# A change to a kernel

A Trainium2 kernel in Tile for eight cores. Each change is traced through the code before it is run; then its result is given, and at the end why.

## The inputs

From the reference program:

~~~python
kernel_name = 'mk_adaln_d1_jaxref_r8_2fb08e'
~~~

The reference program's inputs, by name, type and shape, before any split over the cores:

~~~text
L0_attn_x: bfloat16 [8, 1024, 128]
L0_attn_enc_q: bfloat16 [8, 128, 16]
L0_attn_enc_v: bfloat16 [8, 128, 16]
L0_attn_metric_w1: bfloat16 [128, 64]
L0_attn_metric_b1: bfloat16 [64]
L0_attn_metric_w2: bfloat16 [64, 128]
L0_attn_metric_b2: bfloat16 [128]
L0_attn_base_metric: bfloat16 [8, 16]
L0_attn_hebb_U: bfloat16 [8, 16, 4]
L0_attn_hebb_V: bfloat16 [8, 4, 16]
L0_attn_decoder: bfloat16 [128, 128]
L0_ffn_Wr: bfloat16 [8, 128]
L0_ffn_A: bfloat16 [8, 64, 128]
L0_ffn_Bw: bfloat16 [8, 128, 64]
L0_c: bfloat16 [8, 128]
L0_wmod: bfloat16 [128, 768]
~~~

## The kernel

This version passes the check below. Parts that the changes do not touch are left out, as marked.

~~~python
from contextlib import ExitStack
import numpy as np
import concourse.bass as bass
from concourse import mybir
D = mybir.dt
A = mybir.AluOpType
F = mybir.ActivationFunctionType
X = mybir.AxisListType.X
NH, HD, T, DM = 8, 16, 1024, 128
BIG = 60000.0
SC = 0.25
CHUNKS = ((0, 1, 2), (3,))
def input_shard_spec():
    s = ("core_a", "core_b", "hbm")
    return {"L0_attn_x": (s, None, None), "L0_c": (s, None)}
def _tables():
    p = np.arange(128)
    cols, parts = {}, []
    off = 0
    def add(name, arr):
        nonlocal off
        arr = np.asarray(arr, dtype=np.float64)
        cols[name] = (off, arr.shape[1])
        parts.append(arr)
        off += arr.shape[1]
# ... lines 26 to 29 left out
    add("mask", np.tile(np.concatenate([prev, np.zeros((128, 32)), cur], 1), (1, 4)))
# ... lines 31 to 56 left out
def _layers():
    for p in (1, 2, 4, 8, 16):
        k = p
        while k >= 1:
            yield p, k
            k //= 2
def kernel(tc, ins, outs):
    nc = tc.nc
    V, S, G, P = nc.vector, nc.scalar, nc.gpsimd, nc.tensor
    f16, f32, bf = D.float16, D.float32, D.bfloat16
    out = outs[0]
    big, cols, sm = _tables()
    NB = big.shape[1]
    big_d = nc.inline_tensor(big)
    id_d = nc.inline_tensor(np.eye(128).astype(np.float16))
    sm_d = nc.inline_tensor(sm)
    x_d, c_d = ins["L0_attn_x"], ins["L0_c"]
    LNEXP = "natural_log_exp_and_others"
    with ExitStack() as es:
        sb = es.enter_context(tc.sbuf_pool(name="sb", bufs=1))
        pp = ExitStack()
        ps = pp.enter_context(tc.tile_pool(name="ps", bufs=8, space=bass.MemoryType.PSUM, reuse_waits="tile"))
        def bank(dt=f32, name="bk"):
            return ps.tile([128, 512 if dt == f32 else 1024], dt, name=name, tag="bk")
        def tl(shape, dt, name, **kw):
            return sb.tile(shape, dt, name=name, **kw)
        x8 = tl([128, 8, 128], bf, "x8")
        xa = x_d[0, :, :].rearrange("(b p) d -> p b d", p=128)
        nc.sync.dma_start(out=x8[:, 0:2, :], in_=xa[:, 0:2])
        ccol = tl([128, 1], bf, "ccol")
        nc.scalar.dma_start(out=ccol[:], in_=c_d[:, :].rearrange("a d -> d a"))
        nc.scalar.dma_start(out=x8[:, 2:4, :], in_=xa[:, 2:4])
        S.preload_act_table_set(LNEXP)
        ident_t = tl([128, 128], f16, "ident")
        nc.sync.dma_start(out=ident_t[:], in_=id_d[:, :])
        nc.sync.dma_start(out=x8[:, 4:6, :], in_=xa[:, 4:6])
        nc.sync.dma_start(out=x8[:, 6:8, :], in_=xa[:, 6:8])
        wmod = tl([128, 768], bf, "wmod")
        nc.sync.dma_start(out=wmod[:, 0:256], in_=ins["L0_wmod"][:, 0:256])
        wq = tl([128, NH, HD], bf, "wq")
        nc.sync.dma_start(out=wq[:], in_=ins["L0_attn_enc_q"][:, :, :].rearrange("h d e -> d h e"))
        cs = tl([128, 16], f32, "cs")
        nc.sync.dma_start(out=cs[:], in_=sm_d[:, :])
        nc.sync.dma_start(out=wmod[:, 256:768], in_=ins["L0_wmod"][:, 256:768])
        w1 = tl([128, 64], bf, "w1")
        nc.sync.dma_start(out=w1[:], in_=ins["L0_attn_metric_w1"][:, :])
        b1 = tl([64, 1], bf, "b1")
        nc.sync.dma_start(out=b1[:], in_=ins["L0_attn_metric_b1"][:].rearrange("(p o) -> p o", o=1))
        w2 = tl([64, 128], bf, "w2")
        nc.sync.dma_start(out=w2[:], in_=ins["L0_attn_metric_w2"][:, :])
        b2r = tl([1, 128], bf, "b2r")
        nc.sync.dma_start(out=b2r[:], in_=ins["L0_attn_metric_b2"][:].rearrange("(o n) -> o n", o=1))
        bmr = tl([1, NH, HD], bf, "bmr")
        nc.sync.dma_start(out=bmr[:], in_=ins["L0_attn_base_metric"][:, :].rearrange("(o h) e -> o h e", o=1))
        cb = tl([128, NB], f16, "cb")
        nc.sync.dma_start(out=cb[:], in_=big_d[:, :])
        wv = tl([128, NH, HD], bf, "wv")
        nc.sync.dma_start(out=wv[:], in_=ins["L0_attn_enc_v"][:, :, :].rearrange("h d e -> d h e"))
        dec = tl([128, 128], bf, "dec")
        nc.sync.dma_start(out=dec[:], in_=ins["L0_attn_decoder"][:, :])
        xb = tl([128, 8, 128], bf, "xb")
        nc.sync.dma_start(out=xb[:].rearrange("p (u k) d -> p u (k d)", k=2), in_=x_d[0, :, :].rearrange("(u p k) d -> p u (k d)", p=128, k=2))
        hu = tl([128, 4], bf, "hu")
        nc.sync.dma_start(out=hu[:], in_=ins["L0_attn_hebb_U"][:, :, :].rearrange("h d k -> (h d) k"))
        hv = tl([32, 16], bf, "hv")
        nc.sync.dma_start(out=hv[:], in_=ins["L0_attn_hebb_V"][:, :, :].rearrange("h k e -> (h k) e"))
        wr = tl([8, 128], bf, "wr")
        nc.sync.dma_start(out=wr[:], in_=ins["L0_ffn_Wr"][:, :])
        fa = tl([128, 4, 128], bf, "fa")
        nc.sync.dma_start(out=fa[:], in_=ins["L0_ffn_A"][:, :, :].rearrange("(j e) r h -> (e r) j h", j=4))
        fb = tl([128, 8, 64], bf, "fb")
        nc.sync.dma_start(out=fb[:], in_=ins["L0_ffn_Bw"][:, :, :].rearrange("e h r -> h e r"))
        def cst(name):
            o, n = cols[name]
            return cb[:, o:o + n]
        ident = ident_t[:]
        FT = tl([128, 8, 2, 4, 32], f16, "FT")
        wvec = tl([128, 1], f16, "wvec")
# ... lines 135 to 145 left out
        vp = tl([128, 32, NH, 32], f16, "vp")
        ET = mybir.EngineType
        b1f = tl([64, 1], f32, "b1f")
        b2s = tl([1, 128], f32, "b2s")
        bb = tl([1, 2, 128], f16, "bb")
# ... lines 151 to 162 left out
        st = tl([128, 8, 6], f32, "st")
        mv = tl([128, 8, 2], f32, "mv")
        lv = tl([128, 8], f32, "lv")
        rstd = tl([128, 8], f32, "rstd")
        xT = tl([128, 8, 128], bf, "xT")
        xn = tl([128, 8, 128], f16, "xn")
        hT = tl([128, 64 + T], f16, "hT")
        qt = tl([128, 8, 128], f16, "qt")
        qtm = tl([128, 4, 128], f16, "qtm")
        xc = tl([128, 8, 128], f16, "xc")
        modp = bank(name="modp")
        def bs(k):
            V.bn_stats(st[:, k, :], x8[:, k, :])
        def ba(k):
            V.bn_aggr(mv[:, k, :], st[:, k, :])
        def mkxn(E_, k):
            E_.tensor_scalar(xn[:, k, :], x8[:, k, :], mv[:, k, 0:1], rstd[:, k:k + 1], A.subtract, A.mult)
        G.tensor_copy(wvec[:, 0:1], cs[:, 3:4])
        G.tensor_copy(b1f[:], b1[:])
        G.tensor_scalar(b2s[:], bmr[:].rearrange("o h e -> o (h e)"), 10.0, None, A.mult)
        G.tensor_tensor(b2s[:], b2s[:], b2r[:], A.add)
        G.tensor_copy(bb[:, 0, :], b2s[:])
        bbi = G.tensor_tensor(bb[:, 1, :], b2s[:], bb[:, 0, :], A.subtract)
        warm = bank(name="warm")
        sbk = {}
        with tc.manual_schedule(engines={ET.DVE, ET.PE, ET.Activation, ET.Pool}):
            S.activation(ec[:], ccol[:], F.Exp, scale=-1.0)
            bs(0)
            bs(1)
            ba(0)
            V.tensor_scalar(ec[:], ec[:], 1.0, None, A.add)
            ba(1)
            V.reciprocal(ec[:], ec[:])
            V.tensor_scalar(cen[:], ident, -1.0 / 128, None, A.add)
            xps = []
            for hf in range(2):
                xp_ = bank(name="xp_")
                xps.append(xp_)
                for k in range(4 * hf, 4 * hf + 4):
                    P.matmul(xp_[:, 128 * (k % 4):128 * (k % 4) + 128], lhsT=x8[:, k, :], rhs=ident, start=True, stop=True)
                S.activation(xT[:, 4 * hf:4 * hf + 4, :], xp_[:].rearrange("p (k n) -> p k n", k=4), F.Copy)
                if hf == 0:
                    V.tensor_tensor(scol[:], ec[:], ccol[:], A.mult)
                    bs(2)
                    bs(3)
                    ba(2)
                    ba(3)
            for j in range(2):
                P.matmul(modp[:, j:j + 1], lhsT=wmod[:, 128 * j:128 * j + 128], rhs=scol[:], start=True, stop=True)
            bs(4)
            bs(5)
            V.tensor_scalar(m1[:, 0:1], modp[:, 1:2], 1.0, None, A.add)
            V.tensor_copy(mcol[:, 0:2], modp[:, 0:2])
            V.tensor_copy(sa16[:], modp[:, 0:1])
            V.tensor_scalar(wq1[:], wqf, ca1, None, A.mult)
            ba(4)
            ba(5)
            bs(6)
            wqp = bank(name="wqp")
            P.matmul(wqp[:, 0:128], lhsT=cen[:], rhs=wq1[:], start=True, stop=True)
            P.matmul(wqp[:, 128:256], lhsT=sa16[:].to_broadcast([128, 128]), rhs=wqf, start=True, stop=True)
            S.activation(wqc[:], wqp[:, 0:128], F.Copy)
            S.activation(qrow[:], wqp[:, 128:256], F.Copy)
            bs(7)
            ba(6)
            ba(7)
            S.activation(lv[:], mv[:, :, 1], F.Ln, bias=cs[:, 1:2])
            S.activation(rstd[:], lv[:], F.Exp, scale=-0.5)
            pts = []
            for j in range(2):
                pts.append(bank(name="pt"))
                for k in range(4):
                    P.matmul(pts[j][:, 128 * k:128 * k + 128], lhsT=xT[:, 4 * j + k, :], rhs=wqc[:], start=True, stop=True)
            for k in range(4):
                V.scalar_tensor_tensor(qt[:, k, :], pts[0][:, 128 * k:128 * k + 128], rstd[:, k:k + 1], qrow[:], A.mult, A.add)
                S.activation(qtm[:, k, :], pts[1][:, 128 * k:128 * k + 128], F.Copy, scale=rstd[:, 4 + k:5 + k])
            S.preload_act_table_set("gelu_and_others")
            V.tensor_scalar(qt[:, 0:4, :], qt[:, 0:4, :], 0.0, None, A.max)
            V.tensor_tensor(qt[:, 4:8, :], qtm[:], qrow[:].unsqueeze(1).to_broadcast([128, 4, 128]), A.add)
            V.tensor_scalar(qt[:, 4:8, :], qt[:, 4:8, :], 0.0, None, A.max)
            zp = bank(name="zp")
            for k in range(8):
                P.matmul(zp[:, 0:1], lhsT=qt[:, k, :], rhs=wvec[:], start=(k == 0), stop=(k == 7))
# ... lines 246 to 248 left out
            gel = tl([64, 1], f16, "gel")
            S.activation(gel[:], zp[0:64, 1:2], F.Gelu, bias=b1f[:])
            S.preload_act_table_set(LNEXP)
            mp = bank(name="mp")
            for j in range(2):
                P.matmul(mp[:, 0:128], lhsT=ones1[:], rhs=bb[:, j, :], start=(j == 0), stop=False)
            P.matmul(mp[:, 0:128], lhsT=gel[:].to_broadcast([64, 128]), rhs=w2[:], start=False, stop=True)
            for j in range(2, 6):
                P.matmul(modp[:, j:j + 1], lhsT=wmod[:, 128 * j:128 * j + 128], rhs=scol[:], start=True, stop=True)
            for k in range(3):
                mkxn(V, k)
            V.tensor_copy(mcol[:, 2:6], modp[:, 2:6])
            V.tensor_scalar(m1[:, 1:2], mcol[:, 4:5], 1.0, None, A.add)
            ua = tl([128, 128], f32, "ua")
            mps = tl([128, 128], f32, "mps")
            u0 = tl([128, 128], f32, "u0")
            V.tensor_copy(mps[:], mp[:, 0:128])
            V.scalar_tensor_tensor(ua[:], mps[:], -1.0, mps[:], A.mult, A.min)
            V.tensor_scalar(u0[:], mps[:], 0.1, 0.0, A.mult, A.max)
            S.activation(ua[:], ua[:], F.Exp, scale=0.1)
            S.activation(ua[:], ua[:], F.Ln, bias=1.0)
            V.tensor_tensor(ua[:], ua[:], u0[:], A.add)
            S.activation(ua[:], ua[:], F.Ln, scale=SC * SC)
            srow = tl([128, 128], f16, "srow")
            srow_ins = S.activation(srow[:], ua[:], F.Exp, scale=0.5)
            def vpz(g):
                G.memset(vp[:, g:g + 8].rearrange("p b h e -> p (b h e)").bitcast(f32), 0.0)
            vpz(0)
            for k in range(3, 8):
                mkxn(G, k)
            ub = tl([128, 8, 4], f16, "ub")
            G.tensor_tensor(ub[:], hu[:].unsqueeze(1).to_broadcast([128, 8, 4]), cst("m32").rearrange("p (h k) -> p h k", h=8), A.mult)
            g2 = mcol[:, 2:6:3]
            gsg = tl([128, 2], f32, "gsg")
            gab = tl([128, 2], f32, "gab")
# ... lines 284 to 290 left out
            G.tensor_tensor(gcol[:], gsg[:], gab[:], A.mult)
            cps = tl([128, 130], f16, "cps")
            G.tensor_scalar(cps[:, 0:128], cst("cent"), cb1, None, A.mult)
            G.tensor_copy(cps[:, 128:129], mcol[:, 3:4])
            for g in range(8, 32, 8):
                vpz(g)
            for k in range(8):
                G.tensor_scalar(xc[:, k, :], x8[:, k, :], mv[:, k, 0:1], None, A.subtract)
            for hq in range(4):
                sbk[0, hq] = bank(name="sp_")
                P.matmul(sbk[0, hq][:, 0:384], lhsT=ident, rhs=cst("mask"), start=True, stop=False, skip_group_check=True)
            for _ in range(8):
                P.matmul(warm[:], lhsT=ident, rhs=qt[:, 0:4, :].rearrange("p k n -> p (k n)"), start=True, stop=True)
# ... lines 304 to 310 left out
        def fmul(a, n):
            bs = slice(a, a + n)
            fq = FT[:, bs].rearrange("p b t q e -> p b (t q) e")
            V.tensor_tensor(fq[:, :, :, 0:16], qt[:, bs, :].rearrange("p b (h e) -> p b h e", e=16), srow[:].rearrange("p (h e) -> p h e", e=16).unsqueeze(1).to_broadcast([128, n, 8, 16]), A.mult)
            S.activation(sq[:, bs], fq[:, :, :, 0:16], F.Square)
        def fred(a, n):
            bs = slice(a, a + n)
            V.tensor_reduce(nn[:, bs], sq[:, bs], X, A.add)
        def fhl(j):
            js = slice(4 * j, 4 * j + 4)
            fq = FT[:, js].rearrange("p b t q e -> p b (t q) e")
            nb_ = nn[:, js].unsqueeze(3).to_broadcast([128, 4, 8, 2])
            V.tensor_copy(fq[:, :, :, 16:20:2], nb_)
            V.tensor_tensor(fq[:, :, :, 17:20:2], nb_, fq[:, :, :, 16:20:2], A.subtract)
        def ftr(u):
            fps[u] = [bank(f16, name="fp") for _ in range(2 if u == 0 else 1)]
            for f_ in fps[u]:
                for b in range(2):
                    for t in range(2):
                        P.transpose(f_[:, 256 * t + 128 * b:256 * t + 128 * b + 128], FT[:, 2 * u + b, t].rearrange("p q e -> p (q e)"), ident)
        def fev(u, kind):
            fv = fps[u][-1 if kind else 0][:, 0:512].rearrange("p (t n) -> p t n", t=2)
            o = 256 * u
            dst = lt[:, :, o:o + 256] if kind else ft[:, :, 64 + o:320 + o]
            sc_, bi_ = cs[:, 4 + 2 * kind:5 + 2 * kind], cs[:, 5 + 2 * kind:6 + 2 * kind]
            if u == 3 or (u == 0 and kind):
                S.activation(dst, fv, F.Identity, bias=bi_, scale=sc_)
            else:
                V.tensor_scalar(dst, fv, sc_, bi_, A.mult, A.add)
        R = [16 * len(c) for c in CHUNKS]
        K = [tl([128, 96, R[c]], f16, f"K{c}") for c in range(2)]
        EE = [tl([128, 96, R[c]], f16, f"EE{c}") for c in range(2)]
        nbuf = [[tl([128, 64, R[c]], f16, f"n{c}{i}") for i in range(2)] for c in range(2)]
        def layer(c, li, rs, src, dst, defer=False):
            ops = []
            def tt(o, a, b, op):
                ops.append(lambda: V.tensor_tensor(o, a, b, op))
            def cp(o, a):
                ops.append(lambda: V.tensor_copy(o, a))
            emit_layer(c, li, rs, src, dst, tt, cp)
            if not defer:
                for f in ops:
                    f()
            return ops
        def emit_layer(c, li, rs, src, dst, tt, cp):
            p, k = LAY[li]
            s_, d_ = src[:, 0:64, rs], dst[:, 0:64, rs]
            if k == p:
# ... lines 359 to 367 left out
            def fl(ap):
                if len(ap.shape) == 5:
                    return ap.rearrange("p b m k r -> p b m (k r)") if rs == slice(0, R[c]) else ap
                return ap.rearrange("p b k r -> p b (k r)") if rs == slice(0, R[c]) else ap
            for a_, b_, x_, y_ in prs:
                tt(fl(x_), fl(a_), fl(b_), A.min)
                tt(fl(y_), fl(a_), fl(b_), A.max)
            if k != p:
                n = 2 * p // k
                se = src[:, 0:64, :].rearrange("p (b n k) r -> p b n (k r)", n=n, k=k)
                de = dst[:, 0:64, :].rearrange("p (b n k) r -> p b n (k r)", n=n, k=k)
                cp(de[:, :, 0::n - 1], se[:, :, 0::n - 1])
        LAY = list(_layers())
        def kmin(c, rs):
            V.tensor_tensor(K[c][:, 0:32, rs], K[c][:, 0:32, rs], K[c][:, 64:96, rs], A.min)
        def scores(c, ul):
            u = CHUNKS[c][ul]
            bks = [sbk[u, hq] if (u, hq) in sbk else bank(name="sp_") for hq in range(4)]
            for hq in range(4):
                if (u, hq) in sbk:
                    continue
                P.matmul(bks[hq][:, 0:384], lhsT=ident, rhs=cst("mask"), start=True, stop=False, skip_group_check=True)
            for t in range(2):
                for bpl in range(2):
                    for s in range(4):
                        for hq in range(4):
                            pr = slice(32 * hq, 32 * hq + 32)
                            g = 8 * u + 4 * bpl + s
                            o = 96 * (2 * t + bpl)
                            P.matmul(bks[hq][32 * s:32 * s + 32, o:o + 96], lhsT=lt[pr, t, 32 * g:32 * g + 32], rhs=ft[pr, t, 32 * g:32 * g + 96], start=False, stop=True, skip_group_check=True)
            return bks
        def sevac(c, ul, bks, hqs, E_):
            rs = slice(16 * ul, 16 * ul + 16)
            kv = K[c][:, :, rs].rearrange("p c (b t q) -> p q t b c", t=2, q=4)
            for hq in hqs:
                src = bks[hq][:, 0:384].rearrange("p (t b c) -> p t b c", t=2, b=2)
                if E_ is S:
                    last = S.activation(kv[:, hq], src, F.Relu)
                else:
                    last = V.tensor_scalar(kv[:, hq], src, 0.0, None, A.max)
            return last
        def first(ul):
            rs = slice(16 * ul, 16 * ul + 16)
            kmin(0, rs)
            layer(0, 0, rs, K[0], nbuf[0][0])
        with tc.issue_after(srow_ins.ins), tc.manual_schedule(engines={ET.DVE, ET.PE, ET.Activation}):
# ... lines 414 to 424 left out
            fhl(1)
            V.tensor_copy(ft[:, :, 0:64], ft[:, :, 64:65].to_broadcast([128, 2, 64]))
            b0 = scores(0, 0)
            fev(1, 0)
# ... lines 429 to 436 left out
            first(0)
            b2_ = scores(0, 2)
            sevac(0, 2, b2_, range(4), S)
            first(1)
            fev(3, 0)
            fev(3, 1)
            first(2)
            b3_ = scores(1, 0)
            last = sevac(1, 0, b3_, range(4), S)
        def expop(c, ul):
            rs = slice(16 * ul, 16 * ul + 16)
            d = tl([128, 64, 16], f32, "dd", tag="dd", bufs=2)
            yield S.activation(d[:], K[c][:, 0:64, rs], F.Ln, bias=cs[:, 0:1], scale=1.0 / (SC * SC))
            yield S.activation(d[:], d[:], F.Exp, scale=0.5)
            S.activation(EE[c][:, 0:64, rs], d[:], F.Exp, scale=-1.0)
            G.tensor_tensor(EE[c][:, 64:96, rs], EE[c][:, 0:32, rs], cst("mc").unsqueeze(2).to_broadcast([128, 32, 16]), A.mult)
            yield G.tensor_tensor(EE[c][:, 0:32, rs], EE[c][:, 0:32, rs], EE[c][:, 64:96, rs], A.subtract)
        hb_ = {}
        def pieces1():
            for hf in range(2):
                tp = bank(f16, name="tp")
                for k in range(4):
                    P.transpose(tp[:, 128 * k:128 * k + 128], xn[:, 4 * hf + k, :], ident)
                S.activation(hT[:, 64 + 512 * hf:64 + 512 * hf + 512], tp[:, 0:512], F.Identity, bias=mcol[:, 0:1], scale=ca1)
                if hf == 0:
                    G.tensor_copy(hT[:, 0:64], hT[:, 64:65].to_broadcast([128, 64]))
                yield
            for hf in range(2):
                tp = bank(f16, name="tp")
                for k in range(4):
                    P.transpose(tp[:, 128 * k:128 * k + 128], qt[:, 4 * hf + k, :], ident)
                S.activation(qc[:, 512 * hf:512 * hf + 512], tp[:, 0:512], F.Copy)
                yield
            for gq in range(8):
                pv = bank(name="pv")
                for b in range(4):
                    g = 4 * gq + b
                    P.matmul(pv[0:96, 128 * b:128 * b + 128], lhsT=hT[:, 32 * g:32 * g + 96], rhs=wvf, start=True, stop=True)
                vv = vp[0:96, 4 * gq:4 * gq + 4].rearrange("p b (a two) (x e) -> p (b a) (two x) e", two=2, x=2)[:, :, 0:4:3, :]
                S.activation(vv, pv[0:96, :].rearrange("p (ba two e) -> p ba two e", two=2, e=16), F.Relu)
                yield
            qs = tl([128, T], f16, "qs")
            nqt = bank(name="nqt")
            for j in range(2):
                S.activation(qs[:, 512 * j:512 * j + 512], qc[:, 512 * j:512 * j + 512], F.Square, scale=1.0 / 16)
                for b in range(4 * j, 4 * j + 4):
                    P.matmul(nqt[:, 8 * b:8 * b + 8], lhsT=qs[:, 128 * b:128 * b + 128], rhs=cst("h8"), start=True, stop=True)
                yield
            nqs = tl([128, 64], f32, "nqs")
            S.activation(nqs[:], nqt[:, 0:64], F.Copy)
            rqe = tl([128, 64], f32, "rqe")
            S.activation(rqe[:], nqt[:, 0:64], F.Ln, bias=cs[:, 2:3], scale=256.0)
            S.activation(rqe[:], rqe[:], F.Exp, scale=-0.5)
            G.tensor_scalar(nqs[:], nqs[:], 0.04 / 256, 0.1, A.is_gt, A.mult)
            rqt = tl([128, 8, 8], f16, "rqt")
            G.tensor_tensor(rqt[:].rearrange("p b h -> p (b h)"), rqe[:], nqs[:], A.mult)
            qsc = tl([128, 8, 8, 16], f16, "qsc")
            for j in range(2):
                js = slice(4 * j, 4 * j + 4)
                G.tensor_tensor(qsc[:, js], qt[:, js, :].rearrange("p b (h e) -> p b h e", e=16), rqt[:, js].unsqueeze(3).to_broadcast([128, 4, 8, 16]), A.mult)
            yield
            pb = bank(name="pb")
            fbv = fb[:].rearrange("h (j e) r -> h j (e r)", j=4)
            for j in range(4):
                P.matmul(pb[:, 128 * j:128 * j + 128], lhsT=fbv[:, j, :], rhs=ident, start=True, stop=True)
            S.activation(bt[:], pb[:].rearrange("p (j d) -> p j d", j=4), F.Copy)
            yield
            pa = bank(name="pa")
            for j in range(4):
                P.matmul(pa[:, 128 * j:128 * j + 128], lhsT=fa[:, j, :], rhs=ident, start=True, stop=True)
            S.activation(at[:], pa[:].rearrange("p (j d) -> p j d", j=4), F.Copy)
            yield
            for j in range(4):
                pj = bank(name="pj")
                P.matmul(pj[:, 0:129], lhsT=at[:, j, :], rhs=cps[:, 0:129], start=True, stop=True)
                S.activation(ap_[:, j, 0:129], pj[:, 0:129], F.Copy)
            yield
            qsT = tl([128, T], f16, "qsT")
            for hf in range(2):
                tp = bank(f16, name="tp")
                for k in range(4):
                    P.transpose(tp[:, 128 * k:128 * k + 128], qsc[:, 4 * hf + k].rearrange("p h e -> p (h e)"), ident)
                S.activation(qsT[:, 512 * hf:512 * hf + 512], tp[:, 0:512], F.Copy)
            for j in range(2):
                sl = slice(512 * j, 512 * j + 512)
                hh = bank(name="hh")
                P.matmul(hh[:], lhsT=hm[:].rearrange("p h e -> p (h e)"), rhs=qsT[:, sl], start=True, stop=True)
                S.activation(gt[:, sl], hh[:], F.Copy)
            yield
            for ul in (1, 2, 0):
                yield from expop(0, ul)
        def pieces2():
            yield from expop(1, 0)
        at = tl([128, 4, 128], f16, "at")
        bt = tl([128, 4, 128], f16, "bt")
        ap_ = tl([128, 4, 130], f16, "ap_")
        ut = tl([32, 128], f16, "ut")
        hm0 = tl([128, 16], f32, "hm0")
# ... lines 535 to 547 left out
        x0 = tl([128, 1], f16, "x0")
        x0s = tl([128, 1], bf, "x0s")
        rs0 = tl([1, 1], f32, "rs0")
        l1 = tl([1, 8], f32, "l1")
        pq1 = pieces1()
        def fill(n=1, it=None):
            for _ in range(n):
                next(it or pq1, None)
        def gates1():
# ... lines 557 to 586 left out
            P.matmul(v0p[:, 3:4], lhsT=hm[:].rearrange("p h e -> p (h e)"), rhs=q0[:, 1:2], start=True, stop=True)
            S.activation(n0[:, 2:3], v0p[:, 2:3], F.Ln, bias=cs[:, 2:3], scale=256.0)
            S.activation(n0[:, 0:2], v0p[:, 2:4], F.Copy)
            S.activation(n0[:, 2:3], n0[:, 2:3], F.Exp, scale=-0.5)
            G.tensor_scalar(n0[:, 0:1], n0[:, 0:1], 0.04 / 256, 0.1, A.is_gt, A.mult)
            G.tensor_tensor(n0[:, 0:1], n0[:, 0:1], n0[:, 1:2], A.mult)
            G.tensor_tensor(n0[:, 0:1], n0[:, 0:1], n0[:, 2:3], A.mult)
            G.tensor_tensor(n0[:, 0:1], n0[:, 0:1], q0[:, 0:1], A.add)
            G.tensor_tensor(o0[:], n0[:, 0:1], q0[:, 1:2], A.mult)
            fill(3)
            P.matmul(v0p[:, 4:5], lhsT=decp[:], rhs=o0[:], start=True, stop=False)
            P.matmul(v0p[:, 4:5], lhsT=xc[:, 0, :], rhs=ident[:, 0:1], start=False, stop=True)
            S.activation(x0s[:], v0p[:, 4:5], F.Square)
            S.activation(x0[:], v0p[:, 4:5], F.Copy)
            fill(1)
            lg = bank(name="lg")
            P.matmul(lg[0:1, 8:9], lhsT=x0s[:], rhs=onesb[:], start=True, stop=True)
            P.matmul(lg[0:1, 0:8], lhsT=x0[:], rhs=wrp[:], start=True, stop=True)
            S.activation(rs0[:], lg[0:1, 8:9], F.Ln, bias=cs[0:1, 1:2], scale=1.0 / 128)
            fill(1)
            S.activation(rs0[:], rs0[:], F.Exp, scale=-0.5)
            S.activation(l1[:], lg[0:1, 0:8], F.Copy, scale=rs0[:])
            G.tensor_tensor(l1[:], l1[:], sbwr[:], A.add)
            fill(8)
        def gates():
            m8 = tl([1, 8], f32, "m8")
            V.max(m8[:], l1[:])
            msk = tl([1, 8], f32, "msk")
            G.tensor_scalar(msk[:], l1[:], m8[:, 1:2], None, A.is_ge)
            ls = tl([1, 8], f32, "ls")
            G.tensor_scalar(ls[:], l1[:], m8[:, 0:1], None, A.subtract)
            S.activation(ls[:], ls[:], F.Exp)
            fill(1)
            ex = tl([1, 8], f32, "ex")
            G.tensor_tensor(ex[:], ls[:], msk[:], A.mult)
            sm1 = tl([1, 1], f32, "sm1")
            ej = tl([1, 8], f32, "ej")
            S.activation(ej[:], ex[:], F.Copy, accum_out=sm1[:])
            fill(1)
            S.activation(sm1[:], sm1[:], F.Ln)
            S.activation(sm1[:], sm1[:], F.Exp, scale=-1.0)
            gv = tl([1, 8], f16, "gv")
            S.activation(gv[:], ex[:], F.Copy, scale=sm1[:])
            fill(1)
            gp = bank(name="gp")
            for j in range(2):
                P.matmul(gp[:, 0:4], lhsT=hsel[:, j, :], rhs=gv[:, j:8:2], start=(j == 0), stop=(j == 1))
            gc = tl([128, 4], f32, "gc")
            S.activation(gc[:], gp[:, 0:4], F.Copy)
            btg = tl([128, 4, 128], f16, "btg")
            for j in range(4):
                S.activation(btg[:, j, :], bt[:, j, :], F.Copy, scale=gc[:, j:j + 1])
            fill(1)
            m2p = bank(name="m2p")
            for j in range(4):
                P.matmul(m2p[:, 0:128], lhsT=ap_[:, j, 0:128], rhs=btg[:, j, :], start=(j == 0), stop=False)
            P.matmul(m2p[:, 0:128], lhsT=cps[:, 0:128], rhs=ident, start=False, stop=True)
            k2p = bank(name="k2p")
            for j in range(4):
                P.matmul(k2p[0:1, 0:128], lhsT=ap_[:, j, 128:129], rhs=btg[:, j, :], start=(j == 0), stop=False)
            P.matmul(k2p[0:1, 0:128], lhsT=cps[:, 128:129], rhs=ident, start=False, stop=True)
            k2 = tl([1, 128], f16, "k2")
            m2f = tl([128, 128], f32, "m2f")
            S.activation(m2f[:], m2p[:, 0:128], F.Copy)
            G.tensor_tensor(m2c[:], m2f[:], gb_r, A.mult)
            S.activation(k2[:], k2p[0:1, 0:128], F.Copy)
            P.matmul(k2p[:, 128:256], lhsT=ones1[:], rhs=k2[:], start=True, stop=True)
            k2b = tl([128, 128], f32, "k2b")
            fill(1)
            S.activation(k2b[:], k2p[:, 128:256], F.Copy)
            G.tensor_tensor(k2b[:], k2b[:], gb_r, A.mult)
            for j in range(2):
                G.tensor_tensor(xk[:, 4 * j:4 * j + 4, :], xb[:, 4 * j:4 * j + 4, :], k2b[:].unsqueeze(1).to_broadcast([128, 4, 128]), A.add)
        m2c = tl([128, 128], f16, "m2c")
        xk = tl([128, 8, 128], f16, "xk")
        oT = tl([128, T], f16, "oT")
        ob = tl([128, 4, 2, 128], bf, "ob")
        W = [tl([128, R[c] // 4, 96, 4], f16, f"W{c}") for c in range(2)]
        thr = [tl([128, R[c]], f16, f"thr{c}") for c in range(2)]
        def net(c):
            Rr = R[c]
            ops = []
            cur, bi = K[c], 0
            for li, (p, k) in enumerate(LAY):
                dst = nbuf[c][bi]
                bi ^= 1
                if not (li == 0 and c == 0):
                    ops += layer(c, li, slice(0, Rr), cur, dst, True)
                cur = dst
            f0 = nbuf[c][bi]
            ops.append(lambda: V.tensor_tensor(f0[:, 0:32, :], cur[:, 0:32, :], cur[:, 32:64, :][:, ::-1, :], A.min))
            ops.append(lambda: V.tensor_tensor(f0[:, 32:48, :], f0[:, 0:16, :], f0[:, 16:32, :], A.max))
            ops.append(lambda: V.tensor_tensor(f0[:, 48:56, :], f0[:, 32:40, :], f0[:, 40:48, :], A.max))
            ops.append(lambda: V.tensor_reduce(thr[c][:], f0[:, 48:56, :].rearrange("p c r -> p r c"), X, A.max))
            ops.append(lambda: V.tensor_tensor(cur[:], K[c][:, 0:64, :], thr[c][:].unsqueeze(1).to_broadcast([128, 64, Rr]), A.is_le))
            return ops, cur
        def wmul(E_, c, M, rs):
            def b4(ap):
                return ap.rearrange("p c (b r) -> p c b r", r=4)
            wv_ = W[c][:, rs.start // 4:rs.stop // 4].rearrange("p b c r -> p c b r")
            E_.tensor_tensor(wv_[:, 0:64], b4(M[:, :, rs]), b4(EE[c][:, 0:64, rs]), A.mult)
            E_.tensor_tensor(wv_[:, 64:96], b4(M[:, 0:32, rs]), b4(EE[c][:, 64:96, rs]), A.mult)
        def ties(M):
            ct = tl([128, 32, 8], f16, "ct")
            mr = M[:, :, 0:8]
            G.tensor_tensor(ct[:], mr[:, 0:32], mr[:, 32:64], A.add)
            n = 16
            while n:
                G.tensor_tensor(ct[:, 0:n], ct[:, 0:n], ct[:, n:2 * n], A.add)
                n //= 2
            eq = tl([128, 8], f16, "eq")
            G.tensor_tensor(eq[:], K[0][:, 32, 0:8], thr[0][:, 0:8], A.subtract)
            G.tensor_scalar(eq[:], eq[:], 0.0, None, A.is_equal)
            G.tensor_scalar(ct[:, 0], ct[:, 0], -32.0, None, A.add)
            G.tensor_tensor(eq[:], eq[:], ct[:, 0], A.mult)
            G.tensor_tensor(eq[:], eq[:], EE[0][:, 32, 0:8], A.mult)
            wt0 = W[0][:, 0:2, 32, :]
            G.tensor_tensor(wt0, wt0, eq[:].rearrange("p (b r) -> p b r", r=4), A.subtract)
        evs = [tl([128, 8, 256], bf, f"ev{u}") for u in range(4)]
        ps2 = None
        def bank2(tag, dt=f32, bufs=2, name=None):
            return ps2.tile([128, 512 if dt == f32 else 1024], dt, name=name or tag, tag=tag, bufs=bufs)
        st_ = {}
        def Tr(u, g):
            c, ul = (0, u) if u < 3 else (1, 0)
            if g == 0:
                st_["wt", u] = tl([96, 16, 128], f16, "wt", bufs=2)
            wt = st_["wt", u]
            tp = bank2("wtp", f16)
            for r in range(8):
                P.transpose(tp[0:96, 128 * r:128 * r + 128], W[c][:, 4 * ul + 2 * g + r // 4, :, r % 4], ident)
            src = tp[0:96, :].rearrange("p (r t) -> p r t", r=8)
            S.activation(wt[:, 8 * g:8 * g + 8, :], src, F.Copy)
        def Dn(u):
            wt = st_["wt", u]
            dc = bank2("dc")
            dn, cx = dc[:, 0:256], dc[:, 256:512]
            for h in range(NH):
                hp, h2 = h // 2, h % 2
                P.matmul(dn[32 * hp:32 * hp + 32, :].rearrange("p (b t) -> p b t", b=2), lhsT=cst("onesd")[0:96, 32 * h2:32 * h2 + 32], rhs=wt[:, h:16:8, :], start=(h2 == 0), stop=(h2 == 1))
            for bpl in range(2):
                for s in range(4):
                    g = 8 * u + 4 * bpl + s
                    o = 128 * bpl + 32 * s
                    for h2 in range(2):
                        for hp in range(4):
                            h = 2 * hp + h2
                            P.matmul(cx[32 * hp:32 * hp + 32, o:o + 32], lhsT=vp[0:96, g, h, :], rhs=wt[:, 8 * bpl + h, 32 * s:32 * s + 32], start=(h2 == 0), stop=(h2 == 1), skip_group_check=True)
            rc = tl([128, 256], f32, "rc", bufs=2)
            S.activation(rc[:], dn, F.Ln, bias=cs[:, 0:1])
            S.activation(rc[:], rc[:], F.Exp, scale=-1.0)
            st_["cx", u], st_["rc", u] = cx, rc
        def Rr_(u):
            tsl = slice(256 * u, 256 * u + 256)
            E_ = V if u == 3 else G
            t1 = tl([128, 256], f16, "t1", bufs=2)
            V.tensor_tensor(t1[:], st_["cx", u], st_["rc", u][:], A.mult)
            E_.tensor_tensor(t1[:], t1[:], gt[:, tsl], A.add)
            E_.tensor_tensor(oT[:, tsl], t1[:], qc[:, tsl], A.mult)
        def Xs(u):
            tsl = slice(256 * u, 256 * u + 256)
            xx = bank2("xx")
            xtp, x1p = xx[:, 0:256], xx[:, 256:512]
            P.matmul(xtp, lhsT=decp[:], rhs=oT[:, tsl], start=True, stop=False, skip_group_check=True)
            for k in range(2):
                P.matmul(xx[:, 128 * k:128 * k + 128], lhsT=xc[:, 2 * u + k, :], rhs=ident, start=False, stop=True, skip_group_check=True)
            for k in range(2):
                o = slice(256 + 128 * k, 256 + 128 * k + 128)
                P.matmul(xx[:, o], lhsT=oT[:, 256 * u + k:256 * u + 256:2], rhs=decg[:], start=True, stop=False, skip_group_check=True)
                P.matmul(xx[:, o], lhsT=ident, rhs=xk[:, 2 * u + k, :], start=False, stop=True, skip_group_check=True)
            x1T = tl([128, 256], f16, "x1T", bufs=2)
            x1s = tl([128, 256], bf, "x1s", bufs=2)
            S.activation(x1s[:], xtp, F.Square)
            if u == 3:
                V.tensor_copy(x1T[:], xtp)
            else:
                S.activation(x1T[:], xtp, F.Copy)
            st_["x", u] = (x1T, x1s, x1p)
        def Vs(u):
            x1T, x1s, x1p = st_["x", u]
            yp = bank2("yp")
            for k in range(2):
                P.matmul(yp[:, 256 + k:257 + k], lhsT=x1s[:, k:256:2], rhs=onesb[:], start=True, stop=True)
            rs = tl([128, 2], f32, "rs", bufs=2)
            for k in range(2):
                P.matmul(yp[:, 128 * k:128 * k + 128], lhsT=x1T[:, k:256:2], rhs=m2c[:], start=True, stop=True)
            S.activation(rs[:], yp[:, 256:258], F.Ln, bias=cs[:, 1:2], scale=1.0 / 128)
            S.activation(rs[:], rs[:], F.Exp, scale=-0.5)
            ys = tl([128, 2, 128], f32, "ys", bufs=2)
            if u == 3:
                S.activation(ys[:], x1p.rearrange("p (k d) -> p k d", k=2), F.Copy)
                for k in range(2):
                    V.scalar_tensor_tensor(ob[:, u, k, :], yp[:, 128 * k:128 * k + 128], rs[:, k:k + 1], ys[:, k, :], A.mult, A.add)
            else:
                for k in range(2):
                    S.activation(ys[:, k, :], yp[:, 128 * k:128 * k + 128], F.Copy, scale=rs[:, k:k + 1])
                st_["y", u] = (ys, x1p)
        def Ob(u):
            ys, x1p = st_["y", u]
            V.tensor_tensor(ob[:, u].rearrange("p k d -> p (k d)"), ys[:].rearrange("p k d -> p (k d)"), x1p, A.add)
        def send(u):
            rs = cc.sems[u]
            cc.remote_dma_broadcast_einops(evs[u][:], ob[:, u].rearrange("p k d -> p (k d)"), remote_sem=rs, repeat="R p f -> S p R f")
            cc.wait_inc(rs, 16, acquire=[evs[u][:]])
            o_ = out[:, 256 * u:256 * u + 256, :].rearrange("r (p k) d -> p r (k d)", k=2)
            nc.sync.dma_start(out=o_[:, 0:4], in_=evs[u][:, 0:4, :])
            nc.sync.dma_start(out=o_[:, 4:8], in_=evs[u][:, 4:8, :])
        def TrB(hb):
            if hb == 0:
                st_["wt", 3] = tl([96, 16, 128], f16, "wt", bufs=2)
            wt = st_["wt", 3]
            tp = bank2("wtp", f16)
            for r in range(8):
                P.transpose(tp[0:96, 128 * r:128 * r + 128], W[1][:, 2 * hb + r // 4, :, r % 4], ident)
            src = tp[0:96, :].rearrange("p (r t) -> p r t", r=8)
            V.tensor_copy(wt[:, 8 * hb:8 * hb + 5, :], src[:, 0:5])
            S.activation(wt[:, 8 * hb + 5:8 * hb + 8, :], src[:, 5:8], F.Copy)
# ... lines 804 to 820 left out
        def RB(hb):
            tsl = slice(768 + 128 * hb, 896 + 128 * hb)
            t1 = tl([128, 128], f16, f"t1B{hb}")
            V.tensor_tensor(t1[:], st_["cx", 3, hb], st_["rc", 3, hb][:], A.mult)
            V.tensor_tensor(t1[:], t1[:], gt[:, tsl], A.add)
            V.tensor_tensor(oT[:, tsl], t1[:], qc[:, tsl], A.mult)
# ... lines 827 to 837 left out
        def VB(hb):
# ... lines 839 to 853 left out
            S.activation(rs[ph, :], yp[ph, 256:258], F.Ln, bias=cs[ph, 1:2], scale=1.0 / 128)
            S.activation(rs[ph, :], rs[ph, :], F.Exp, scale=-0.5)
            S.activation(ys[ph, :], xp[ph, 0:256], F.Copy)
            for k in range(2):
                V.scalar_tensor_tensor(ob[ph, 3, k, :], yp[ph, 128 * k:128 * k + 128], rs[ph, k:k + 1], ys[ph, 128 * k:128 * k + 128], A.mult, A.add)
        def sendB(hb):
            ph = slice(64 * hb, 64 * hb + 64)
            rs = cc.sems[3 + hb]
            cc.remote_dma_broadcast_einops(evs[3][ph], ob[ph, 3].rearrange("p k d -> p (k d)"), remote_sem=rs, repeat="R p f -> S p R f")
            cc.wait_inc(rs, 16, acquire=[evs[3][ph]])
            o_ = out[:, 768:1024, :].rearrange("r (p k) d -> p r (k d)", k=2)
            nc.sync.dma_start(out=o_[ph], in_=evs[3][ph])
        def background():
            with tc.issue_after(l1i.ins):
                for ul in range(3):
                    expo(0, ul)
        opsA, MA = net(0)
        opsB, MB = net(1)
        with tc.manual_schedule(engines={ET.DVE, ET.PE, ET.Activation, ET.Pool}):
            gates1()
            for i, f in enumerate(opsA):
                if i == 14:
                    gates()
                    kmin(1, slice(0, 16))
                    fill(100)
                    fill(100, pieces2())
                f()
        pp.close()
        ps2 = es.enter_context(tc.tile_pool(name="ps2", bufs=1, space=bass.MemoryType.PSUM, reuse_waits="tile"))
        cc = es.enter_context(tc.collective(replica_groups=[list(range(8))], shared_outs=[e_[:] for e_ in evs], sems=5))
        nb = [0]
        def dve(n):
            for f in opsB[nb[0]:nb[0] + n]:
                f()
            nb[0] += n
        with tc.manual_schedule(engines={ET.DVE, ET.PE, ET.Activation, ET.Pool}):
            for ul in (1, 2, 0):
                wmul(V, 0, MA, slice(16 * ul, 16 * ul + 16))
            ties(MA)
            Tr(1, 0)
            Tr(1, 1)
            Tr(2, 0)
            Dn(1)
            Tr(2, 1)
            Tr(0, 0)
            Dn(2)
            Tr(0, 1)
            dve(11)
            Rr_(1)
            Xs(1)
            Dn(0)
            dve(11)
            Rr_(2)
            Vs(1)
            dve(9)
            Rr_(0)
            Ob(1)
            send(1)
            Xs(2)
            Vs(2)
            dve(7)
            Ob(2)
            send(2)
            Xs(0)
            Vs(0)
            dve(8)
            Ob(0)
            send(0)
            dve(100)
            wmul(V, 1, MB, slice(0, 8))
            wmul(V, 1, MB, slice(8, 16))
            TrB(0)
            TrB(1)
# ... lines 927 to 937 left out
~~~

## The check

Each version is built for the chip and then run in the instruction-level simulator with its race detector on. The run must end, and the outputs must be finite and agree with the reference within bounds. A version can fail by a data race, a semaphore race, a deadlock, NaN or inf, wrong values, a read of memory that it has not written, or a refusal by the build. The simulator fills memory that was never written with NaN and refuses most reads of bytes that still belong to an earlier tile. Tile gives a tile its slot at its first write; tiles of one tag take their slots in the order in which the code first writes them, while other ready work may be reordered; a deadlock over slots is found when the kernel is built.

## Change 1, to the kernel above

~~~diff
--- before.py
+++ after.py
@@ -90,24 +90,24 @@
         ident_t = tl([128, 128], f16, "ident")
         nc.sync.dma_start(out=ident_t[:], in_=id_d[:, :])
         nc.sync.dma_start(out=x8[:, 4:6, :], in_=xa[:, 4:6])
-        nc.sync.dma_start(out=x8[:, 6:8, :], in_=xa[:, 6:8])
         wmod = tl([128, 768], bf, "wmod")
         nc.sync.dma_start(out=wmod[:, 0:256], in_=ins["L0_wmod"][:, 0:256])
         wq = tl([128, NH, HD], bf, "wq")
         nc.sync.dma_start(out=wq[:], in_=ins["L0_attn_enc_q"][:, :, :].rearrange("h d e -> d h e"))
+        nc.sync.dma_start(out=x8[:, 6:8, :], in_=xa[:, 6:8])
         cs = tl([128, 16], f32, "cs")
         nc.sync.dma_start(out=cs[:], in_=sm_d[:, :])
-        nc.sync.dma_start(out=wmod[:, 256:768], in_=ins["L0_wmod"][:, 256:768])
         w1 = tl([128, 64], bf, "w1")
         nc.sync.dma_start(out=w1[:], in_=ins["L0_attn_metric_w1"][:, :])
+        b2r = tl([1, 128], bf, "b2r")
+        nc.sync.dma_start(out=b2r[:], in_=ins["L0_attn_metric_b2"][:].rearrange("(o n) -> o n", o=1))
+        bmr = tl([1, NH, HD], bf, "bmr")
+        nc.sync.dma_start(out=bmr[:], in_=ins["L0_attn_base_metric"][:, :].rearrange("(o h) e -> o h e", o=1))
         b1 = tl([64, 1], bf, "b1")
         nc.sync.dma_start(out=b1[:], in_=ins["L0_attn_metric_b1"][:].rearrange("(p o) -> p o", o=1))
         w2 = tl([64, 128], bf, "w2")
         nc.sync.dma_start(out=w2[:], in_=ins["L0_attn_metric_w2"][:, :])
-        b2r = tl([1, 128], bf, "b2r")
-        nc.sync.dma_start(out=b2r[:], in_=ins["L0_attn_metric_b2"][:].rearrange("(o n) -> o n", o=1))
-        bmr = tl([1, NH, HD], bf, "bmr")
-        nc.sync.dma_start(out=bmr[:], in_=ins["L0_attn_base_metric"][:, :].rearrange("(o h) e -> o h e", o=1))
+        nc.sync.dma_start(out=wmod[:, 256:768], in_=ins["L0_wmod"][:, 256:768])
         cb = tl([128, NB], f16, "cb")
         nc.sync.dma_start(out=cb[:], in_=big_d[:, :])
         wv = tl([128, NH, HD], bf, "wv")
@@ -178,15 +178,13 @@
         def mkxn(E_, k):
             E_.tensor_scalar(xn[:, k, :], x8[:, k, :], mv[:, k, 0:1], rstd[:, k:k + 1], A.subtract, A.mult)
         G.tensor_copy(wvec[:, 0:1], cs[:, 3:4])
-        G.tensor_copy(b1f[:], b1[:])
-        G.tensor_scalar(b2s[:], bmr[:].rearrange("o h e -> o (h e)"), 10.0, None, A.mult)
-        G.tensor_tensor(b2s[:], b2s[:], b2r[:], A.add)
-        G.tensor_copy(bb[:, 0, :], b2s[:])
-        bbi = G.tensor_tensor(bb[:, 1, :], b2s[:], bb[:, 0, :], A.subtract)
         warm = bank(name="warm")
         sbk = {}
         with tc.manual_schedule(engines={ET.DVE, ET.PE, ET.Activation, ET.Pool}):
             S.activation(ec[:], ccol[:], F.Exp, scale=-1.0)
+            def vpz(g):
+                G.memset(vp[:, g:g + 8].rearrange("p b h e -> p (b h e)").bitcast(f32), 0.0)
+            vpz(0)
             bs(0)
             bs(1)
             ba(0)
@@ -211,23 +209,31 @@
                 P.matmul(modp[:, j:j + 1], lhsT=wmod[:, 128 * j:128 * j + 128], rhs=scol[:], start=True, stop=True)
             bs(4)
             bs(5)
+            ba(4)
+            ba(5)
             V.tensor_scalar(m1[:, 0:1], modp[:, 1:2], 1.0, None, A.add)
             V.tensor_copy(mcol[:, 0:2], modp[:, 0:2])
             V.tensor_copy(sa16[:], modp[:, 0:1])
             V.tensor_scalar(wq1[:], wqf, ca1, None, A.mult)
-            ba(4)
-            ba(5)
             bs(6)
             wqp = bank(name="wqp")
             P.matmul(wqp[:, 0:128], lhsT=cen[:], rhs=wq1[:], start=True, stop=True)
             P.matmul(wqp[:, 128:256], lhsT=sa16[:].to_broadcast([128, 128]), rhs=wqf, start=True, stop=True)
+            S.activation(lv[:, 0:4], mv[:, 0:4, 1], F.Ln, bias=cs[:, 1:2])
+            S.activation(rstd[:, 0:4], lv[:, 0:4], F.Exp, scale=-0.5)
             S.activation(wqc[:], wqp[:, 0:128], F.Copy)
             S.activation(qrow[:], wqp[:, 128:256], F.Copy)
             bs(7)
             ba(6)
             ba(7)
-            S.activation(lv[:], mv[:, :, 1], F.Ln, bias=cs[:, 1:2])
-            S.activation(rstd[:], lv[:], F.Exp, scale=-0.5)
+            S.activation(lv[:, 4:8], mv[:, 4:8, 1], F.Ln, bias=cs[:, 1:2])
+            S.activation(rstd[:, 4:8], lv[:, 4:8], F.Exp, scale=-0.5)
+            mkxn(G, 5)
+            G.tensor_copy(b1f[:], b1[:])
+            G.tensor_scalar(b2s[:], bmr[:].rearrange("o h e -> o (h e)"), 10.0, None, A.mult)
+            G.tensor_tensor(b2s[:], b2s[:], b2r[:], A.add)
+            G.tensor_copy(bb[:, 0, :], b2s[:])
+            bbi = G.tensor_tensor(bb[:, 1, :], b2s[:], bb[:, 0, :], A.subtract)
             pts = []
             for j in range(2):
                 pts.append(bank(name="pt"))
@@ -255,7 +261,7 @@
             P.matmul(mp[:, 0:128], lhsT=gel[:].to_broadcast([64, 128]), rhs=w2[:], start=False, stop=True)
             for j in range(2, 6):
                 P.matmul(modp[:, j:j + 1], lhsT=wmod[:, 128 * j:128 * j + 128], rhs=scol[:], start=True, stop=True)
-            for k in range(3):
+            for k in range(5):
                 mkxn(V, k)
             V.tensor_copy(mcol[:, 2:6], modp[:, 2:6])
             V.tensor_scalar(m1[:, 1:2], mcol[:, 4:5], 1.0, None, A.add)
@@ -271,10 +277,7 @@
             S.activation(ua[:], ua[:], F.Ln, scale=SC * SC)
             srow = tl([128, 128], f16, "srow")
             srow_ins = S.activation(srow[:], ua[:], F.Exp, scale=0.5)
-            def vpz(g):
-                G.memset(vp[:, g:g + 8].rearrange("p b h e -> p (b h e)").bitcast(f32), 0.0)
-            vpz(0)
-            for k in range(3, 8):
+            for k in (6, 7):
                 mkxn(G, k)
             ub = tl([128, 8, 4], f16, "ub")
             G.tensor_tensor(ub[:], hu[:].unsqueeze(1).to_broadcast([128, 8, 4]), cst("m32").rearrange("p (h k) -> p h k", h=8), A.mult)
@@ -373,6 +376,7 @@
                 tt(fl(x_), fl(a_), fl(b_), A.min)
                 tt(fl(y_), fl(a_), fl(b_), A.max)
             if k != p:
+                assert rs == slice(0, R[c])
                 n = 2 * p // k
                 se = src[:, 0:64, :].rearrange("p (b n k) r -> p b n (k r)", n=n, k=k)
                 de = dst[:, 0:64, :].rearrange("p (b n k) r -> p b n (k r)", n=n, k=k)
@@ -440,7 +444,9 @@
             first(1)
             fev(3, 0)
             fev(3, 1)
+            layer(0, 1, slice(0, 32), nbuf[0][0], nbuf[0][1])
             first(2)
+            layer(0, 1, slice(32, 48), nbuf[0][0], nbuf[0][1])
             b3_ = scores(1, 0)
             last = sevac(1, 0, b3_, range(4), S)
         def expop(c, ul):
@@ -451,7 +457,7 @@
             S.activation(EE[c][:, 0:64, rs], d[:], F.Exp, scale=-1.0)
             G.tensor_tensor(EE[c][:, 64:96, rs], EE[c][:, 0:32, rs], cst("mc").unsqueeze(2).to_broadcast([128, 32, 16]), A.mult)
             yield G.tensor_tensor(EE[c][:, 0:32, rs], EE[c][:, 0:32, rs], EE[c][:, 64:96, rs], A.subtract)
-        hb_ = {}
+        st_ = {}
         def pieces1():
             for hf in range(2):
                 tp = bank(f16, name="tp")
@@ -475,6 +481,24 @@
                 vv = vp[0:96, 4 * gq:4 * gq + 4].rearrange("p b (a two) (x e) -> p (b a) (two x) e", two=2, x=2)[:, :, 0:4:3, :]
                 S.activation(vv, pv[0:96, :].rearrange("p (ba two e) -> p ba two e", two=2, e=16), F.Relu)
                 yield
+            pb = bank(name="pb")
+            fbv = fb[:].rearrange("h (j e) r -> h j (e r)", j=4)
+            for j in range(4):
+                P.matmul(pb[:, 128 * j:128 * j + 128], lhsT=fbv[:, j, :], rhs=ident, start=True, stop=True)
+            S.activation(bt[:], pb[:].rearrange("p (j d) -> p j d", j=4), F.Copy)
+            yield
+            pa = bank(name="pa")
+            for j in range(4):
+                P.matmul(pa[:, 128 * j:128 * j + 128], lhsT=fa[:, j, :], rhs=ident, start=True, stop=True)
+            S.activation(at[:], pa[:].rearrange("p (j d) -> p j d", j=4), F.Copy)
+            yield
+            for j in range(4):
+                pj = bank(name="pj")
+                P.matmul(pj[:, 0:129], lhsT=at[:, j, :], rhs=cps[:, 0:129], start=True, stop=True)
+                S.activation(ap_[:, j, 0:129], pj[:, 0:129], F.Copy)
+            yield
+            for ul in (1, 2, 0):
+                yield from expop(0, ul)
             qs = tl([128, T], f16, "qs")
             nqt = bank(name="nqt")
             for j in range(2):
@@ -495,22 +519,6 @@
                 js = slice(4 * j, 4 * j + 4)
                 G.tensor_tensor(qsc[:, js], qt[:, js, :].rearrange("p b (h e) -> p b h e", e=16), rqt[:, js].unsqueeze(3).to_broadcast([128, 4, 8, 16]), A.mult)
             yield
-            pb = bank(name="pb")
-            fbv = fb[:].rearrange("h (j e) r -> h j (e r)", j=4)
-            for j in range(4):
-                P.matmul(pb[:, 128 * j:128 * j + 128], lhsT=fbv[:, j, :], rhs=ident, start=True, stop=True)
-            S.activation(bt[:], pb[:].rearrange("p (j d) -> p j d", j=4), F.Copy)
-            yield
-            pa = bank(name="pa")
-            for j in range(4):
-                P.matmul(pa[:, 128 * j:128 * j + 128], lhsT=fa[:, j, :], rhs=ident, start=True, stop=True)
-            S.activation(at[:], pa[:].rearrange("p (j d) -> p j d", j=4), F.Copy)
-            yield
-            for j in range(4):
-                pj = bank(name="pj")
-                P.matmul(pj[:, 0:129], lhsT=at[:, j, :], rhs=cps[:, 0:129], start=True, stop=True)
-                S.activation(ap_[:, j, 0:129], pj[:, 0:129], F.Copy)
-            yield
             qsT = tl([128, T], f16, "qsT")
             for hf in range(2):
                 tp = bank(f16, name="tp")
@@ -523,8 +531,6 @@
                 P.matmul(hh[:], lhsT=hm[:].rearrange("p h e -> p (h e)"), rhs=qsT[:, sl], start=True, stop=True)
                 S.activation(gt[:, sl], hh[:], F.Copy)
             yield
-            for ul in (1, 2, 0):
-                yield from expop(0, ul)
         def pieces2():
             yield from expop(1, 0)
         at = tl([128, 4, 128], f16, "at")
@@ -607,7 +613,7 @@
             S.activation(rs0[:], rs0[:], F.Exp, scale=-0.5)
             S.activation(l1[:], lg[0:1, 0:8], F.Copy, scale=rs0[:])
             G.tensor_tensor(l1[:], l1[:], sbwr[:], A.add)
-            fill(8)
+            fill(7)
         def gates():
             m8 = tl([1, 8], f32, "m8")
             V.max(m8[:], l1[:])
@@ -655,8 +661,7 @@
             fill(1)
             S.activation(k2b[:], k2p[:, 128:256], F.Copy)
             G.tensor_tensor(k2b[:], k2b[:], gb_r, A.mult)
-            for j in range(2):
-                G.tensor_tensor(xk[:, 4 * j:4 * j + 4, :], xb[:, 4 * j:4 * j + 4, :], k2b[:].unsqueeze(1).to_broadcast([128, 4, 128]), A.add)
+            st_["k2b"] = k2b
         m2c = tl([128, 128], f16, "m2c")
         xk = tl([128, 8, 128], f16, "xk")
         oT = tl([128, T], f16, "oT")
@@ -670,7 +675,7 @@
             for li, (p, k) in enumerate(LAY):
                 dst = nbuf[c][bi]
                 bi ^= 1
-                if not (li == 0 and c == 0):
+                if not (li < 2 and c == 0):
                     ops += layer(c, li, slice(0, Rr), cur, dst, True)
                 cur = dst
             f0 = nbuf[c][bi]
@@ -706,7 +711,6 @@
         ps2 = None
         def bank2(tag, dt=f32, bufs=2, name=None):
             return ps2.tile([128, 512 if dt == f32 else 1024], dt, name=name or tag, tag=tag, bufs=bufs)
-        st_ = {}
         def Tr(u, g):
             c, ul = (0, u) if u < 3 else (1, 0)
             if g == 0:
@@ -876,7 +880,9 @@
                     gates()
                     kmin(1, slice(0, 16))
                     fill(100)
-                    fill(100, pieces2())
+                    k2b = st_["k2b"]
+                    for j in range(2):
+                        G.tensor_tensor(xk[:, 4 * j:4 * j + 4, :], xb[:, 4 * j:4 * j + 4, :], k2b[:].unsqueeze(1).to_broadcast([128, 4, 128]), A.add)
                 f()
         pp.close()
         ps2 = es.enter_context(tc.tile_pool(name="ps2", bufs=1, space=bass.MemoryType.PSUM, reuse_waits="tile"))
@@ -890,6 +896,7 @@
             for ul in (1, 2, 0):
                 wmul(V, 0, MA, slice(16 * ul, 16 * ul + 16))
             ties(MA)
+            p2 = pieces2()
             Tr(1, 0)
             Tr(1, 1)
             Tr(2, 0)
@@ -900,17 +907,20 @@
             Tr(0, 1)
             dve(11)
             Rr_(1)
+            fill(1, p2)
             Xs(1)
             Dn(0)
             dve(11)
             Rr_(2)
             Vs(1)
+            fill(1, p2)
             dve(9)
             Rr_(0)
             Ob(1)
             send(1)
             Xs(2)
             Vs(2)
+            fill(1, p2)
             dve(7)
             Ob(2)
             send(2)
~~~

### Trace

1. Hunks in order.
 - Sync loads: `x8[:, 6:8]`, `b2r`, `bmr`, `wmod[:, 256:768]` change place on one queue.
 - Pool: the `b1f`/`b2s`/`bb` chain moves from before the first manual block to after `rstd[:, 4:8]`; `vpz` is defined at the block's head and `vpz(0)` runs there.
 - `ba(4)`, `ba(5)` move up; the `lv`/`rstd` activations split into columns 0:4 and 4:8; `mkxn(G, 5)` is added; `mkxn(V, k)` covers 0..4 and Pool keeps 6, 7.
 - `emit_layer` gains `assert rs == slice(0, R[c])` under `k != p`.
 - `layer(0, 1, ...)` runs on rows 0:32 and 32:48 in the scores block; `net` skips `li < 2` for c = 0.
 - `hb_` goes and `st_` moves up.
 - `pieces1`: pb, pa, pj and three `expop` come before qs/nqt; `fill(8)` becomes `fill(7)`.
 - `xk` moves from `gates` to after `fill(100)`, through `st_["k2b"]`.
 - `pieces2` is drawn by three `fill(1, p2)` in the last phase.

2. Loads. Does any reader lose its writer? Every moved `dma_start` is still issued in the load section, into the same tile and bytes. `x8[:, 6:8]` is first read by `bs(6)` and by the hf = 1 matmuls; `wmod[:, 256:768]` by `for j in range(2, 6)`, after `mp`. All readers come later in the code, so Tile's dependency tracking supplies each wait. No load depends on a compute result, so PE stalling on the late `wmod` cannot form a cycle.

3. Statistics. `S.activation(lv[:, 0:4], mv[:, 0:4, 1], ...)` needs `ba(0)`..`ba(3)`: 0 and 1 are at the head, 2 and 3 in the `hf == 0` branch, all before it. The second half needs `ba(4)`, `ba(5)` (moved after `bs(5)`) and `ba(6)`, `ba(7)` (directly before). Each `ba(k)` follows its `bs(k)`: 4, 5 then ba 4, 5; bs 6; bs 7; ba 6, 7. The `rstd` halves cover columns 0..7. `qt` reads `rstd[:, k]` for 0..3 and `qtm` reads 4..7, both after.

4. `xn` coverage. DVE writes 0,1,2,3,4; Pool writes 5, then 6,7: eight blocks, each once. `mkxn(G, 5)` reads `rstd[:, 5:6]`, written by ACT two lines above it, and `mv[:, 5]`, from the moved `ba(5)`. Operands are SBUF, legal for Pool.

5. Pool queue in the first block: `vpz(0)`, `mkxn(G,5)`, `b1f`, `b2s` twice, `bb` twice, later `mkxn(G,6)`, `mkxn(G,7)`. Can this order lock? `mkxn(G,5)` waits on ACT's rstd. ACT reaches rstd after `wqc` and `qrow`, which wait on PE and DVE, neither of which waits on Pool's moved chain by then. `wvec` was copied before the block and is read by `zp`. ACT's Gelu then waits on `b1f`, and PE's first `mp` matmul on `bb`; both come after rstd in the code. No edge returns. `bbi` is assigned before the omitted lines 246 to 248 and 304 to 310; none of the text between its old and new places is hidden.

6. `vpz(0)` writes `vp[:, 0:8]`; ACT's Relu writes into `vp` come in `pieces1`, far later. The calls `vpz(8)`, `vpz(16)`, `vpz(24)` still find the name and cover the rest of 32. Zeros cannot overwrite data, because the order in code remains memset then Relu, and Tile tracks that overlap.

7. The new assert. Does `layer(0, 1, slice(0, 32), ...)` trip it? `_layers` yields (1,1), (2,2), (2,1), (4,4)... Index 1 is (2,2), so `k == p` and the branch with the assert is skipped. From index 2 on only `net` calls, with `slice(0, Rr)`, which equals `slice(0, R[c])`. It holds.

8. Layer 1 buffers. `net(0)` gives li 0 the destination `nbuf[0][0]` and li 1 `nbuf[0][1]`; the new calls use exactly source `nbuf[0][0]`, destination `nbuf[0][1]`. Rows 0:32 need `first(0)` and `first(1)`, both issued before. Rows 32:48 need `first(2)`, issued before. In `net`, `cur` and `bi` still advance for skipped layers, so li 2 reads `nbuf[0][1]` whole: 32 + 16 = 48 rows = `R[0]`. Operand rank: `fl` does not merge k and r for a partial `rs`, giving p, b, k, r for a four-dimensional view, no more than the four dimensions already used on DVE by `FT`. The pair construction in lines 359 to 367 is left out, so its views are not inspected.

9. `i == 14` in `opsA`. Layer 1 takes at least two ops per pair list out of `opsA`, so the index falls later in the net. Fourteen ops still occur well before the end: thirteen layers remain, each with at least a min and a max. `gates` reads `l1`, produced by `gates1` beforehand, so a shift is harmless.

10. `pieces1` draws. Pieces 1-4 are transposes and 5-12 are pv; now 13 = pb, 14 = pa, 15 = pj, 16-24 = expop, then qs/nqt (2), qsc, qsT/gt. Is `bt` there before `btg`? The printed `gates1` draws are 3+1+1+7 = 12, and `gates` draws 3 before `btg`: at least 15, plus any in the hidden lines. `bt` is at 13. `ap_` at 15 precedes `m2p`, reached after 16. Pj reads `at` from 14 and `cps` from the first block.

11. Early `expop(0, ul)` reads `K[0][:, 0:64, rs]` after its `kmin` and nothing later writes `K[0]`, since the mask goes to `cur`, an `nbuf`. Moved later are qs, qsc and gt; `gt` is read in `Rr_`, after `fill(100)` exhausts the generator. The hidden part of `gates1` might read one of them, but the printed remainder uses its own `q0`, `n0`, `o0`.

12. Banks. The largest piece takes four banks (pj, or tp, tp, hh, hh), each with its reader issued in the same piece. Of the banks of `pieces1`, `nqt` alone spans draws; with `gp`, `m2p`, `k2p` transient and `v0p`, `lg` read out before `gates`, eight slots are not exhausted in the printed lines.

13. `xk` and `st_`. `gates()` sets `st_["k2b"]`; the loop reads it after `fill(100)`, inside the same `i == 14` branch. The later `st_ = {}` is gone, so nothing rebinds the name. `xk` is first read in `Xs(1)`, later. `hb_` has no printed use.

14. `pieces2`. It has three yields. Draw 1 does Ln, draw 2 Exp, draw 3 the Exp into `EE[1]` plus both Pool ops, because a yielded call is evaluated before suspension. Draws sit after `Rr_(1)`, `Vs(1)`, `Vs(2)`; `wmul(V, 1, ...)` comes after. `K[1]` had `kmin(1)` at i = 14. `dd` has two slots; this is the fourth user and its predecessors are read out by the end of `fill(100)`. Pool's ops follow `Rr_` work and await ACT.

15. Weighing. The riskiest new access is li 2 of `net(0)` reading `nbuf[0][1]`, closed by the two `layer(0, 1, ...)` calls that cover rows 0:48 with k = p = 2. Next is `EE[1]` in `wmul`, closed by the third draw. Residual risk lies in the hidden pair views and `gates1`. The forecast is that the version passes.

Verdict before the run: it passes the check (chance of passing: 88 in 100).

### Result

The version passed the check.

## Why change 1 passed

A near version read memory that it had not written, or went out of bounds:

~~~text
concourse.bass_interp.WorkerFailure: Worker process crashed during simulation: 1 (exit code 1), 2 (exit code 1), 3 (exit code 1), 4 (exit code 1), 5 (exit code 1), 6 (exit code 1), 7 (exit code 1), 8 (exit code 1)
Worker 1 raised RuntimeError: Attempt to read data for sbuf tensor bb_164 (id: 35) accessed memory that's uninitialized
(The other workers' errors are in this exception's `raised`, and on stderr.)
~~~

From that version to this one:

~~~diff
--- before.py
+++ after.py
@@ -183,4 +183,7 @@
         with tc.manual_schedule(engines={ET.DVE, ET.PE, ET.Activation, ET.Pool}):
             S.activation(ec[:], ccol[:], F.Exp, scale=-1.0)
+            def vpz(g):
+                G.memset(vp[:, g:g + 8].rearrange("p b h e -> p (b h e)").bitcast(f32), 0.0)
+            vpz(0)
             bs(0)
             bs(1)
@@ -226,4 +229,10 @@
             S.activation(lv[:, 4:8], mv[:, 4:8, 1], F.Ln, bias=cs[:, 1:2])
             S.activation(rstd[:, 4:8], lv[:, 4:8], F.Exp, scale=-0.5)
+            mkxn(G, 5)
+            G.tensor_copy(b1f[:], b1[:])
+            G.tensor_scalar(b2s[:], bmr[:].rearrange("o h e -> o (h e)"), 10.0, None, A.mult)
+            G.tensor_tensor(b2s[:], b2s[:], b2r[:], A.add)
+            G.tensor_copy(bb[:, 0, :], b2s[:])
+            bbi = G.tensor_tensor(bb[:, 1, :], b2s[:], bb[:, 0, :], A.subtract)
             pts = []
             for j in range(2):
@@ -269,13 +278,4 @@
             srow = tl([128, 128], f16, "srow")
             srow_ins = S.activation(srow[:], ua[:], F.Exp, scale=0.5)
-            def vpz(g):
-                G.memset(vp[:, g:g + 8].rearrange("p b h e -> p (b h e)").bitcast(f32), 0.0)
-            vpz(0)
-            mkxn(G, 5)
-            G.tensor_copy(b1f[:], b1[:])
-            G.tensor_scalar(b2s[:], bmr[:].rearrange("o h e -> o (h e)"), 10.0, None, A.mult)
-            G.tensor_tensor(b2s[:], b2s[:], b2r[:], A.add)
-            G.tensor_copy(bb[:, 0, :], b2s[:])
-            bbi = G.tensor_tensor(bb[:, 1, :], b2s[:], bb[:, 0, :], A.subtract)
             for k in (6, 7):
                 mkxn(G, k)
~~~

The moved Pool chain could most easily have broken this change. It writes `b1f`, `b2s` and `bb`, and it used to stand before the first manual block. Its readers are `S.activation(gel[:], zp[0:64, 1:2], F.Gelu, bias=b1f[:])` and `P.matmul(mp[:, 0:128], lhsT=ones1[:], rhs=bb[:, j, :], start=(j == 0), stop=False)`.

In the passing version the chain follows `S.activation(rstd[:, 4:8], lv[:, 4:8], F.Exp, scale=-0.5)`. `G.tensor_copy(bb[:, 0, :], b2s[:])` and `bbi = G.tensor_tensor(bb[:, 1, :], ...)` therefore come in the code before both readers, and each read depends on the write in front of it.

The near version put the same lines after `srow_ins`, behind those readers. Its message is "Attempt to read data for sbuf tensor bb_164 (id: 35) accessed memory that's uninitialized". The message names the tensor and not the instruction; the reader is likely the first `mp` matmul, since a read traced before any write of its tile has nothing to wait for. That rule comes from the code and the message together: Tile orders a read only after writes already traced. The `b1f` read had the same fault there, but the message does not name it.

The other moves keep writer before reader too: `ba(4)` to `ba(7)` before the second `lv` half, and rows 0:32 and 32:48 of `nbuf[0][1]` before the net goes on.

On a chip. No chip run of this version is shown, and a pass in the simulator leaves that open.

The trace in hindsight. The forecast was right. Step 5 decided it: the moved chain stands before the Gelu and before the first `mp` matmul. It asked about a lock, though the run of the near version shows that an unwritten read was the risk, and step 15 ranked `nbuf[0][1]` riskiest instead.

False in step 4: "written by ACT two lines above it". The `rstd[:, 4:8]` activation is the line directly above `mkxn(G, 5)`, and the line two above writes `lv[:, 4:8]`; the order that the step argues from still holds. The counts of step 10 recount correctly: the printed fills of `gates1` are 3, 1, 1 and 7, which make 12, `gates` draws 3 before `btg`, which makes 15, and `bt` is at draw 13, `at` at 14, `ap_` at 15 and `expop` at 16 to 24.

Steps 8, 10, 11 and 12 rested partly on left-out lines; the pass settles those doubts for the simulator only.

To carry over. When a block of writes is moved later in a Tile kernel, check that every first read of its tiles still comes after it in the code, since a read traced before any write of its tile gets no wait and meets unwritten memory.
